# Mamba-2 block with gated MLP, then ternary-weight squared-ReLU feed-forward

A Trainium2 kernel in Tile, and a series of changes to it. Each change is traced through the code, then its result is given.

The kernel handles 4096 rows in 16 groups of 256, and each group passes through `stage_in`, `stage_ssm`, `stage_mlp` and `stage_ffn` in the same loop step. Weights are loaded once into `const`, and in step 0 `prepare_ffn_weights` quantizes `wfc` and `wproj` in place and folds the low-rank update into `wfc`. TensorE does the projections, transposes and chunked state-space products into eight PSUM banks split over the tags `mm`, `tr` and `sd`; ScalarE, VectorE and GpSimd do the elementwise work and write its results to SBUF. The convolution tail and the recurrent state pass between groups through `halo[0]` and `state[0]`. The framework derives all semaphores from tile accesses, and a tile waits at its first write until a slot of its tag is released.

## The inputs

The reference program's inputs, by name, type and shape:

~~~text
L0_attn_hidden_states: float32 [4, 1024, 256]
L0_attn_norm_w: float32 [256]
L0_attn_in_proj_w: float32 [1288, 256]
L0_attn_conv_w: float32 [768, 4]
L0_attn_conv_b: float32 [768]
L0_attn_dt_bias: float32 [8]
L0_attn_A_log: float32 [8]
L0_attn_D: float32 [8]
L0_attn_ssm_norm_w: float32 [512]
L0_attn_out_proj_w: float32 [256, 512]
L0_attn_post_norm_w: float32 [256]
L0_attn_gate_w: float32 [704, 256]
L0_attn_up_w: float32 [704, 256]
L0_attn_down_w: float32 [256, 704]
L0_ffn_fast_b: float32 [16, 16]
L0_ffn_w_fc: float32 [1024, 256]
L0_ffn_w_proj: float32 [256, 1024]
L0_ffn_u: float32 [1024, 16]
L0_ffn_v: float32 [16, 256]
L0_ffn_gate: float32 []
~~~

## The kernel

This version passes the check below.

~~~python
from contextlib import ExitStack
import concourse.bass as bass
import concourse.tile as tile
from concourse import mybir
from concourse.masks import make_identity
from concourse._compat import with_exitstack
F32 = mybir.dt.float32
AF = mybir.ActivationFunctionType
ALU = mybir.AluOpType
PSUM = bass.MemoryType.PSUM
P = 128
B, L, DM = 4, 1024, 256
DI, NS, NH, HD, KC = 512, 128, 8, 64, 4
CONV = DI + 2 * NS
NX = CONV // P
NZ = DI // P
INTER = 704
HID = 1024
NHID = HID // P
RANK = 16
NK = DM // P
GT = 256
NJ = GT // P
EPS = 1e-6
LN_EPS = 1e-5
ICH = [(i, min(P, INTER - i)) for i in range(0, INTER, P)]
NI = len(ICH)
@with_exitstack
def mamba_mlp_then_bitlinear_ffn(
    ctx: ExitStack,
    tc: tile.TileContext,
    x,
    norm_w,
    in_wT,
    conv_w,
    conv_b,
    dt_bias,
    A_log,
    D,
    ssm_w,
    out_wT,
    post_w,
    gate_wT,
    up_wT,
    down_wT,
    fast_bT,
    fc_wT,
    proj_wT,
    uT,
    v,
    lora_gate,
    out,
):
    nc = tc.nc
    const = ctx.enter_context(tc.tile_pool(name="const", bufs=1))
    io = ctx.enter_context(tc.tile_pool(name="io", bufs=3))
    w2 = ctx.enter_context(tc.tile_pool(name="w2", bufs=2))
    w3 = ctx.enter_context(tc.tile_pool(name="w3", bufs=3))
    sm = ctx.enter_context(tc.tile_pool(name="sm", bufs=3))
    ps_mm = ctx.enter_context(tc.tile_pool(name="ps_mm", bufs=3, space=PSUM))
    ps_tr = ctx.enter_context(tc.tile_pool(name="ps_tr", bufs=2, space=PSUM))
    ps_sd = ctx.enter_context(tc.tile_pool(name="ps_sd", bufs=3, space=PSUM))
    def mm_tile(name):
        return ps_mm.tile([P, 512], F32, tag="mm", name=name)
    def tr_tile(name):
        return ps_tr.tile([P, 512], F32, tag="tr", name=name)
    def sd_tile(name):
        return ps_sd.tile([P, 512], F32, tag="sd", name=name)
    ident = const.tile([P, P], F32, name="ident")
    make_identity(nc, ident)
    ones = const.tile([P, P], F32, name="ones")
    nc.gpsimd.memset(ones, 1.0)
    upto = const.tile([P, P], F32, name="upto")
    nc.gpsimd.affine_select(
        out=upto, in_=ones, compare_op=ALU.is_ge, fill=0.0, base=0,
        pattern=[[1, P]], channel_multiplier=-1,
    )
    after = const.tile([P, P], F32, name="after")
    nc.gpsimd.affine_select(
        out=after, in_=ones, compare_op=ALU.is_gt, fill=0.0, base=0,
        pattern=[[-1, P]], channel_multiplier=1,
    )
    eps_t = const.tile([P, 1], F32, name="eps_t")
    nc.gpsimd.memset(eps_t, EPS)
    ln_eps_t = const.tile([P, 1], F32, name="ln_eps_t")
    nc.gpsimd.memset(ln_eps_t, LN_EPS)
    def load(src, shape, name, eng=None):
        t = const.tile(shape, F32, name=name)
        (eng or nc.gpsimd).dma_start(t, src)
        return t
    win = const.tile([P, NK, DI + CONV + NH], F32, name="win")
    in_v = in_wT.rearrange("(k p) c -> p k c", p=P)
    norm_s = load(norm_w, [P, NK], "norm_s")
    nc.gpsimd.dma_start(win[:, :, DI:], in_v[:, :, DI:])
    nc.gpsimd.dma_start(win[:, :, :DI], in_v[:, :, :DI])
    cw = load(conv_w, [P, NX, KC], "cw")
    cb = load(conv_b, [P, NX], "cb")
    dtb = load(dt_bias.partition_broadcast(P), [P, NH], "dtb")
    alog = load(A_log.partition_broadcast(P), [P, NH], "alog")
    d_bc = load(D.partition_broadcast(P), [P, NH], "d_bc")
    ssm_s = load(ssm_w, [P, NZ], "ssm_s")
    post_s = load(post_w, [P, NK], "post_s")
    wout = load(out_wT.rearrange("(k p) m -> p k m", p=P), [P, NZ, DM], "wout")
    wgate = load(gate_wT.rearrange("(k p) c -> p k c", p=P), [P, NK, INTER], "wgate")
    wup = load(up_wT.rearrange("(k p) c -> p k c", p=P), [P, NK, INTER], "wup")
    wdown = const.tile([P, NI, DM], F32, name="wdown")
    n_full = INTER // P
    nc.gpsimd.dma_start(
        wdown[:, :n_full, :], down_wT[: n_full * P, :].rearrange("(k p) m -> p k m", p=P)
    )
    if INTER % P:
        nc.gpsimd.dma_start(wdown[: INTER % P, n_full, :], down_wT[n_full * P :, :])
    wfc = load(fc_wT.rearrange("(k p) c -> p k c", p=P), [P, NK, HID], "wfc")
    wproj = load(proj_wT.rearrange("(k p) m -> p k m", p=P), [P, NHID, DM], "wproj")
    u_sb = load(uT, [RANK, HID], "u_sb")
    v_sb = load(v, [RANK, DM], "v_sb")
    fb_sb = load(fast_bT, [RANK, RANK], "fb_sb")
    gate_bc = load(lora_gate.partition_broadcast(P), [P, 1], "gate_bc")
    a_exp = const.tile([P, NH], F32, name="a_exp")
    nc.scalar.activation(a_exp, alog, AF.Exp)
    a_neg = const.tile([P, NH], F32, name="a_neg")
    nc.vector.tensor_scalar_mul(a_neg, a_exp, -1.0)
    def quantize(w, nk, width, name):
        n_in = nk * P
        scale = w2.tile([P, HID], F32, tag="q_scale", name=f"{name}_scale", bufs=1)
        step = min(512, width)
        for c0 in range(0, width, step):
            ps = mm_tile(f"{name}_sum_{c0}")
            for k in range(nk):
                ab = w3.tile([P, 512], F32, tag="m", name=f"{name}_abs_{c0}_{k}")
                nc.scalar.activation(ab[:, :step], w[:, k, c0 : c0 + step], AF.Abs)
                nc.tensor.matmul(
                    ps[:, :step], ones, ab[:, :step], start=(k == 0), stop=(k == nk - 1)
                )
            nc.vector.tensor_scalar(
                scale[:, c0 : c0 + step], ps[:, :step], 1.0 / n_in, 1e-5, ALU.mult, ALU.max
            )
        for c0 in range(0, width, step):
            sc = scale[:, c0 : c0 + step]
            half = w2.tile([P, 512], F32, tag="xs", name=f"{name}_half_{c0}")
            nc.vector.tensor_scalar_mul(half[:, :step], sc, 0.5)
            nhalf = w2.tile([P, 512], F32, tag="xw", name=f"{name}_nhalf_{c0}")
            nc.vector.tensor_scalar_mul(nhalf[:, :step], sc, -0.5)
            for k in range(nk):
                wk = w[:, k, c0 : c0 + step]
                hi = w2.tile([P, 512], F32, tag="xdt", name=f"{name}_hi_{c0}_{k}")
                lo = w2.tile([P, 512], F32, tag="xd", name=f"{name}_lo_{c0}_{k}")
                nc.vector.tensor_tensor(hi[:, :step], wk, half[:, :step], ALU.is_gt)
                nc.vector.tensor_tensor(lo[:, :step], wk, nhalf[:, :step], ALU.is_lt)
                nc.gpsimd.tensor_tensor(hi[:, :step], hi[:, :step], lo[:, :step], ALU.subtract)
                nc.gpsimd.tensor_tensor(hi[:, :step], hi[:, :step], wk, ALU.subtract)
                nc.gpsimd.tensor_tensor(hi[:, :step], hi[:, :step], wk, ALU.add)
                nc.gpsimd.tensor_tensor(wk, hi[:, :step], sc, ALU.mult)
    def prepare_ffn_weights():
        quantize(wfc, NK, HID, "fc")
        quantize(wproj, NHID, DM, "proj")
        pv = mm_tile("pv")
        nc.tensor.matmul(pv[:RANK, :DM], fb_sb, v_sb, start=True, stop=True)
        fv = const.tile([RANK, DM], F32, name="fv")
        nc.vector.tensor_copy(fv, pv[:RANK, :DM])
        for k in range(NK):
            for c0 in range(0, HID, 512):
                pl = mm_tile(f"pl_{k}_{c0}")
                nc.tensor.matmul(
                    pl, fv[:, k * P : (k + 1) * P], u_sb[:, c0 : c0 + 512], start=True, stop=True
                )
                nc.vector.scalar_tensor_tensor(
                    wfc[:, k, c0 : c0 + 512], pl, gate_bc, wfc[:, k, c0 : c0 + 512],
                    ALU.mult, ALU.add,
                )
    def inv_sqrt(src, n, scale, eps, name):
        std = sm.tile([P, NJ], F32, tag="std", name=f"std_{name}")
        nc.scalar.activation(std[:, :n], src, AF.Sqrt, bias=eps, scale=scale)
        inv = sm.tile([P, NJ], F32, tag="inv", name=f"inv_{name}", bufs=6)
        nc.vector.reciprocal(inv[:, :n], std[:, :n])
        return inv
    def sum_squares(src, dst, width, name):
        junk = w2.tile([P, 512], F32, tag="junk", name=f"junk_{name}")
        nc.scalar.activation(junk[:, :width], src, AF.Square, accum_out=dst)
    def to_channels(src_of, scale, name):
        tiles = [src_of(j) for j in range(NJ)]
        t_sb = w3.tile([P, NK, GT], F32, tag="chan", name=f"chan_{name}", bufs=4)
        for k in range(NK):
            pt = tr_tile(f"pt_{name}_{k}")
            for j in range(NJ):
                nc.tensor.transpose(
                    pt[:, j * P : (j + 1) * P], tiles[j][:, k * P : (k + 1) * P], ident
                )
            if scale is None:
                nc.scalar.copy(t_sb[:, k, :], pt[:, :GT])
            else:
                nc.vector.tensor_scalar_mul(t_sb[:, k, :], pt[:, :GT], scale[:, k : k + 1])
        return t_sb
    def rms_to_channels(src, scale, name):
        ssq = sm.tile([P, NJ], F32, tag="ssq", name=f"ssq_{name}")
        for j in range(NJ):
            sum_squares(src[:, j, :], ssq[:, j : j + 1], DM, f"{name}_{j}")
        inv = inv_sqrt(ssq, NJ, 1.0 / DM, eps_t, name)
        def normed(j):
            t = w3.tile([P, DM], F32, tag="normed", name=f"normed_{name}_{j}", bufs=4)
            nc.gpsimd.tensor_scalar(t, src[:, j, :], inv[:, j : j + 1], None, ALU.mult)
            return t
        return to_channels(normed, scale, name)
    def layernorm(src, dst_of, name):
        mv = sm.tile([P, NJ, 2], F32, tag="mv", name=f"mv_{name}")
        for j in range(NJ):
            st = sm.tile([P, 6], F32, tag="bn", name=f"bn_{name}_{j}")
            nc.vector.bn_stats(st, src[:, j, :])
            nc.vector.bn_aggr(mv[:, j, :], st)
        inv = inv_sqrt(mv[:, :, 1], NJ, 1.0, ln_eps_t, name)
        for j in range(NJ):
            nc.vector.tensor_scalar(
                dst_of(j), src[:, j, :], mv[:, j, 0:1], inv[:, j : j + 1],
                ALU.subtract, ALU.mult,
            )
    x_v = x.rearrange("(g j p) d -> g p j d", p=P, j=NJ)
    out_v = out.rearrange("(g j p) d -> g p j d", p=P, j=NJ)
    halo = [None]
    state = [None]
    def stage_in(g):
        first = g % (L // GT) == 0
        xg = io.tile([P, NJ, DM], F32, tag="xg", name=f"xg_{g}", bufs=4)
        nc.sync.dma_start(xg, x_v[g])
        hT = rms_to_channels(xg, norm_s, f"in_{g}")
        pd = mm_tile(f"pd_{g}")
        for j in range(NJ):
            for k in range(NK):
                nc.tensor.matmul(
                    pd[:, j * NH : (j + 1) * NH], hT[:, k, j * P : (j + 1) * P],
                    win[:, k, DI + CONV :], start=(k == 0), stop=(k == NK - 1),
                )
        W = NJ * NH
        def small(tag, width=W, bufs=2):
            return sm.tile([P, width], F32, tag=tag, name=f"{tag}_{g}", bufs=bufs)
        raw_dt = small("raw_dt")
        nc.vector.tensor_tensor(
            raw_dt.rearrange("p (j h) -> p j h", h=NH),
            pd[:, :W].rearrange("p (j h) -> p j h", h=NH),
            dtb.unsqueeze(1).to_broadcast([P, NJ, NH]), ALU.add,
        )
        mag = small("mag")
        nc.vector.scalar_tensor_tensor(mag, raw_dt, -1.0, raw_dt, ALU.mult, ALU.max)
        e = small("e")
        nc.scalar.activation(e, mag, AF.Exp, scale=-1.0)
        one_e = small("one_e")
        nc.vector.tensor_scalar_add(one_e, e, 1.0)
        ln_e = small("ln_e")
        nc.scalar.activation(ln_e, one_e, AF.Ln)
        den = small("den")
        nc.vector.tensor_scalar_add(den, one_e, -1.0)
        tiny = small("tiny")
        nc.vector.tensor_single_scalar(tiny, den, 0.0, ALU.is_equal)
        nc.vector.tensor_tensor(den, den, tiny, ALU.add)
        nc.vector.tensor_tensor(ln_e, ln_e, tiny, ALU.add)
        nc.vector.reciprocal(den, den)
        nc.vector.tensor_tensor(ln_e, ln_e, den, ALU.mult)
        nc.vector.tensor_tensor(ln_e, ln_e, e, ALU.mult)
        dt = small("dt", bufs=3)
        nc.vector.scalar_tensor_tensor(dt, raw_dt, 0.0, ln_e, ALU.max, ALU.add)
        a = small("a", bufs=3)
        nc.vector.tensor_tensor(
            a.rearrange("p (j h) -> p j h", h=NH), dt.rearrange("p (j h) -> p j h", h=NH),
            a_neg.unsqueeze(1).to_broadcast([P, NJ, NH]), ALU.mult,
        )
        pa = mm_tile(f"pa_{g}")
        for i, m in enumerate((upto, after, ones)):
            nc.tensor.matmul(pa[:, i * W : (i + 1) * W], m, a, start=True, stop=True)
        dec = small("dec", 3 * W, bufs=3)
        nc.scalar.activation(dec, pa[:, : 3 * W], AF.Exp)
        zs = w2.tile([P, NJ, DI], F32, tag="zs", name=f"zs_{g}")
        for j in range(NJ):
            pz = mm_tile(f"pz_{g}_{j}")
            for k in range(NK):
                nc.tensor.matmul(
                    pz, hT[:, k, j * P : (j + 1) * P], win[:, k, :DI],
                    start=(k == 0), stop=(k == NK - 1),
                )
            nc.scalar.activation(zs[:, j, :], pz, AF.Silu)
        xbc = w2.tile([P, NX, GT], F32, tag="xbc", name=f"xbc_{g}")
        new_halo = sm.tile([P, NX, KC - 1], F32, tag="halo", name=f"halo_{g}", bufs=2)
        for c in range(NX):
            pc = mm_tile(f"pc_{g}_{c}")
            for k in range(NK):
                nc.tensor.matmul(
                    pc[:, :GT], win[:, k, DI + c * P : DI + (c + 1) * P], hT[:, k, :],
                    start=(k == 0), stop=(k == NK - 1),
                )
            raw = w3.tile([P, KC - 1 + GT], F32, tag="raw", name=f"raw_{g}_{c}")
            if first:
                nc.gpsimd.memset(raw[:, : KC - 1], 0.0)
            else:
                nc.gpsimd.tensor_copy(raw[:, : KC - 1], halo[0][:, c, :])
            nc.scalar.copy(raw[:, KC - 1 :], pc[:, :GT])
            nc.gpsimd.tensor_copy(new_halo[:, c, :], raw[:, GT:])
            acc = w3.tile([P, GT], F32, tag="acc", name=f"acc_{g}_{c}")
            nc.vector.tensor_scalar_mul(acc, raw[:, :GT], cw[:, c, 0:1])
            for k in range(1, KC):
                nc.vector.scalar_tensor_tensor(
                    acc, raw[:, k : k + GT], cw[:, c, k : k + 1], acc, ALU.mult, ALU.add
                )
            nc.scalar.activation(xbc[:, c, :], acc, AF.Silu, bias=cb[:, c : c + 1])
        halo[0] = new_halo
        return xg, zs, xbc, dt, a, dec
    def stage_ssm(g, xg, zs, xbc, dt, a, dec):
        W = NJ * NH
        per_batch = L // P
        gated = w2.tile([P, NJ, DI], F32, tag="gated", name=f"gated_{g}")
        ssq = sm.tile([P, NJ], F32, tag="ssq_y", name=f"ssq_y_{g}")
        def heads(ap):
            return ap.rearrange("p (h d) -> p h d", d=HD)
        def by_head(ap):
            return ap.unsqueeze(2).to_broadcast([P, NH, HD])
        for j in range(NJ):
            n = f"{g}_{j}"
            chunk = (g * NJ + j) % per_batch
            js = slice(j * P, (j + 1) * P)
            jh = slice(j * NH, (j + 1) * NH)
            bT, cT = xbc[:, NZ, js], xbc[:, NZ + 1, js]
            px = tr_tile(f"px_{n}")
            for i in range(NZ):
                nc.tensor.transpose(px[:, i * P : (i + 1) * P], xbc[:, i, js], ident)
            xs = w2.tile([P, DI], F32, tag="xs", name=f"xs_{n}")
            nc.scalar.copy(xs, px)
            xdt = w2.tile([P, DI], F32, tag="xdt", name=f"xdt_{n}")
            nc.vector.tensor_tensor(heads(xdt), heads(xs), by_head(dt[:, jh]), ALU.mult)
            xd = w2.tile([P, DI], F32, tag="xd", name=f"xd_{n}")
            nc.gpsimd.tensor_tensor(heads(xd), heads(xs), by_head(d_bc), ALU.mult)
            pg = sd_tile(f"pg_{n}")
            nc.tensor.matmul(pg[:, :P], bT, cT, start=True, stop=True)
            bc = w2.tile([P, P], F32, tag="bc", name=f"bc_{n}")
            nc.vector.tensor_tensor(bc, pg[:, :P], upto, ALU.mult)
            py = sd_tile(f"py_{n}")
            HH = NH // 2
            for half in range(2):
                au = w2.tile([P, HH, P], F32, tag="au", name=f"au_{n}_{half}")
                ah = a[:, j * NH + half * HH : j * NH + (half + 1) * HH]
                nc.gpsimd.tensor_tensor(
                    au, upto.unsqueeze(1).to_broadcast([P, HH, P]),
                    ah.unsqueeze(2).to_broadcast([P, HH, P]), ALU.mult,
                )
                pe = sd_tile(f"pe_{n}_{half}")
                nc.tensor.matmul(
                    pe, after, au.rearrange("p h t -> p (h t)"), start=True, stop=True
                )
                m = w3.tile([P, HH, P], F32, tag="m", name=f"m_{n}_{half}")
                nc.scalar.activation(m.rearrange("p h t -> p (h t)"), pe, AF.Exp)
                nc.vector.tensor_tensor(
                    m, m, bc.unsqueeze(1).to_broadcast([P, HH, P]), ALU.mult
                )
                for i in range(HH):
                    hs = slice((half * HH + i) * HD, (half * HH + i + 1) * HD)
                    nc.tensor.matmul(py[:, hs], m[:, i, :], xdt[:, hs], start=True, stop=True)
            y = gated[:, j, :]
            if chunk == 0:
                nc.vector.tensor_tensor(y, py, xd, ALU.add)
            else:
                pi = sd_tile(f"pi_{n}")
                nc.tensor.matmul(pi, cT, state[0], start=True, stop=True)
                nc.vector.tensor_tensor(heads(y), heads(pi), by_head(dec[:, jh]), ALU.mult)
                nc.vector.tensor_tensor(y, py, y, ALU.add)
                nc.gpsimd.tensor_tensor(y, y, xd, ALU.add)
            if chunk < per_batch - 1:
                pb = tr_tile(f"pb_{n}")
                nc.tensor.transpose(pb[:, :P], bT, ident)
                b_sb = w2.tile([P, NS], F32, tag="b_sb", name=f"b_sb_{n}")
                nc.scalar.copy(b_sb, pb[:, :P])
                xw = w2.tile([P, DI], F32, tag="xw", name=f"xw_{n}")
                nc.gpsimd.tensor_tensor(
                    heads(xw), heads(xdt), by_head(dec[:, W + j * NH : W + (j + 1) * NH]),
                    ALU.mult,
                )
                pst = sd_tile(f"pst_{n}")
                nc.tensor.matmul(pst, b_sb, xw, start=True, stop=True)
                new = w3.tile([P, DI], F32, tag="state", name=f"state_{n}")
                if chunk == 0:
                    nc.vector.tensor_copy(new, pst)
                else:
                    nc.gpsimd.tensor_tensor(
                        heads(new), heads(state[0]),
                        by_head(dec[:, 2 * W + j * NH : 2 * W + (j + 1) * NH]), ALU.mult,
                    )
                    nc.vector.tensor_tensor(new, pst, new, ALU.add)
                state[0] = new
            nc.gpsimd.tensor_tensor(y, y, zs[:, j, :], ALU.mult)
            sum_squares(y, ssq[:, j : j + 1], DI, f"y_{n}")
        inv = inv_sqrt(ssq, NJ, 1.0 / DI, eps_t, f"y_{g}")
        x1 = w2.tile([P, NJ, DM], F32, tag="x1", name=f"x1_{g}")
        for j in range(NJ):
            pt = tr_tile(f"pt_y_{g}_{j}")
            for i in range(NZ):
                nc.tensor.transpose(
                    pt[:, i * P : (i + 1) * P], gated[:, j, i * P : (i + 1) * P], ident
                )
            gT = w2.tile([P, NZ, P], F32, tag="gT", name=f"gT_{g}_{j}")
            nc.vector.tensor_tensor(
                gT, pt.rearrange("p (i t) -> p i t", t=P),
                ssm_s.unsqueeze(2).to_broadcast([P, NZ, P]), ALU.mult,
            )
            po = mm_tile(f"po_{g}_{j}")
            for i in range(NZ):
                nc.tensor.matmul(
                    po[:, :DM], gT[:, i, :], wout[:, i, :], start=(i == 0), stop=(i == NZ - 1)
                )
            nc.vector.scalar_tensor_tensor(
                x1[:, j, :], po[:, :DM], inv[:, j : j + 1], xg[:, j, :], ALU.mult, ALU.add
            )
        return x1
    def stage_mlp(g, xg, x1):
        h2T = rms_to_channels(x1, post_s, f"mlp_{g}")
        nc.gpsimd.tensor_tensor(xg, xg, x1, ALU.add)
        act = w2.tile([P, NI, GT], F32, tag="act", name=f"act_{g}")
        for i, (c0, m) in enumerate(ICH):
            pgt = mm_tile(f"pgt_{g}_{i}")
            pup = mm_tile(f"pup_{g}_{i}")
            for ps, w in ((pgt, wgate), (pup, wup)):
                for k in range(NK):
                    nc.tensor.matmul(
                        ps[:m, :GT], w[:, k, c0 : c0 + m], h2T[:, k, :],
                        start=(k == 0), stop=(k == NK - 1),
                    )
            sg = w2.tile([P, GT], F32, tag="sg", name=f"sg_{g}_{i}")
            nc.scalar.activation(sg[:m], pgt[:m, :GT], AF.Silu)
            nc.vector.tensor_tensor(act[:m, i, :], pup[:m, :GT], sg[:m], ALU.mult)
        for j in range(NJ):
            pdn = mm_tile(f"pdn_{g}_{j}")
            for i, (c0, m) in enumerate(ICH):
                nc.tensor.matmul(
                    pdn[:, :DM], act[:m, i, j * P : (j + 1) * P], wdown[:m, i, :],
                    start=(i == 0), stop=(i == NI - 1),
                )
            nc.vector.tensor_tensor(xg[:, j, :], pdn[:, :DM], xg[:, j, :], ALU.add)
        yg = w2.tile([P, NJ, DM], F32, tag="yg", name=f"yg_{g}")
        layernorm(xg, lambda j: yg[:, j, :], f"ln1_{g}")
        return yg
    def stage_ffn(g, yg):
        yT = to_channels(lambda j: yg[:, j, :], None, f"ffn_{g}")
        r = w2.tile([P, NHID, GT], F32, tag="r", name=f"r_{g}")
        for i in range(NHID):
            pf = mm_tile(f"pf_{g}_{i}")
            for k in range(NK):
                nc.tensor.matmul(
                    pf[:, :GT], wfc[:, k, i * P : (i + 1) * P], yT[:, k, :],
                    start=(k == 0), stop=(k == NK - 1),
                )
            rl = w2.tile([P, GT], F32, tag="rl", name=f"rl_{g}_{i}")
            nc.scalar.activation(rl, pf[:, :GT], AF.Relu)
            nc.gpsimd.tensor_tensor(r[:, i, :], rl, rl, ALU.mult)
        for j in range(NJ):
            pp = mm_tile(f"pp_{g}_{j}")
            for i in range(NHID):
                nc.tensor.matmul(
                    pp[:, :DM], r[:, i, j * P : (j + 1) * P], wproj[:, i, :],
                    start=(i == 0), stop=(i == NHID - 1),
                )
            nc.vector.tensor_tensor(yg[:, j, :], pp[:, :DM], yg[:, j, :], ALU.add)
        og = io.tile([P, NJ, DM], F32, tag="og", name=f"og_{g}", bufs=2)
        layernorm(yg, lambda j: og[:, j, :], f"ln2_{g}")
        nc.sync.dma_start(out_v[g], og)
    n_groups = B * L // GT
    after_in, after_ssm, after_mlp = {}, {}, {}
    for step in range(n_groups):
        if step < n_groups:
            after_in[step] = stage_in(step)
        if step == 0:
            prepare_ffn_weights()
        g = step
        if 0 <= g < n_groups:
            got = after_in.pop(g)
            after_ssm[g] = (got[0], stage_ssm(g, *got))
        g = step
        if 0 <= g < n_groups:
            after_mlp[g] = stage_mlp(g, *after_ssm.pop(g))
        g = step
        if 0 <= g < n_groups:
            stage_ffn(g, after_mlp.pop(g))
def kernel(**inputs):
    import numpy as np
    import concourse.bacc as bacc
    from concourse.bass_utils import run_bass_kernel_spmd
    def given(name):
        return np.asarray(inputs[name])
    def transposed(name):
        return np.ascontiguousarray(given(name).T)
    def by_partition(name):
        a = given(name)
        a = a.reshape(a.shape[0] // P, P, -1).transpose(1, 0, 2)
        return np.ascontiguousarray(a.reshape(P, a.shape[1], -1))
    laid = {
        "x": given("L0_attn_hidden_states").reshape(B * L, DM),
        "norm_w": by_partition("L0_attn_norm_w")[:, :, 0],
        "in_wT": transposed("L0_attn_in_proj_w"),
        "conv_w": by_partition("L0_attn_conv_w"),
        "conv_b": by_partition("L0_attn_conv_b")[:, :, 0],
        "dt_bias": given("L0_attn_dt_bias"),
        "A_log": given("L0_attn_A_log"),
        "D": given("L0_attn_D"),
        "ssm_w": by_partition("L0_attn_ssm_norm_w")[:, :, 0],
        "out_wT": transposed("L0_attn_out_proj_w"),
        "post_w": by_partition("L0_attn_post_norm_w")[:, :, 0],
        "gate_wT": transposed("L0_attn_gate_w"),
        "up_wT": transposed("L0_attn_up_w"),
        "down_wT": transposed("L0_attn_down_w"),
        "fast_bT": transposed("L0_ffn_fast_b"),
        "fc_wT": transposed("L0_ffn_w_fc"),
        "proj_wT": transposed("L0_ffn_w_proj"),
        "uT": transposed("L0_ffn_u"),
        "v": given("L0_ffn_v"),
        "lora_gate": given("L0_ffn_gate").reshape(1),
    }
    nc = bacc.Bacc("TRN2", target_bir_lowering=False, num_devices=1)
    arrays, args = {}, []
    for name, a in laid.items():
        a = np.ascontiguousarray(a)
        arrays[f"in_{name}"] = a
        args.append(
            nc.dram_tensor(f"in_{name}", a.shape, mybir.dt.from_np(a.dtype), kind="ExternalInput").ap()
        )
    args.append(nc.dram_tensor("out", (B * L, DM), F32, kind="ExternalOutput").ap())
    with tile.TileContext(nc) as tc:
        mamba_mlp_then_bitlinear_ffn(tc, *args)
    r = run_bass_kernel_spmd(nc, [arrays], core_ids=[0])
    return r.results[0]["out"].reshape(B, L, DM)
~~~

## The check

Each version is built for the chip and then run in the instruction-level simulator with its race detector on. The run must end, and the outputs must be finite and agree with the reference within bounds. A version can fail by a data race (a PSUM bank conflict among them), a semaphore race, a deadlock, NaN or inf, wrong values, a read of memory that it has not written, or a refusal by the build. The simulator fills memory that was never written with NaN and refuses most reads of bytes that still belong to an earlier tile. Tile gives a tile its slot at its first write; tiles of one tag take their slots in the order in which the code first writes them, while other ready work may be reordered; a deadlock over slots is found when the kernel is built.

## Change 1, to the kernel above

~~~diff
--- before.py
+++ after.py
@@ -127,7 +127,7 @@
         for c0 in range(0, width, step):
             ps = mm_tile(f"{name}_sum_{c0}")
             for k in range(nk):
-                ab = w3.tile([P, 512], F32, tag="m", name=f"{name}_abs_{c0}_{k}")
+                ab = w3.tile([P, 512], F32, tag="q_abs", name=f"{name}_abs_{c0}_{k}", bufs=2)
                 nc.scalar.activation(ab[:, :step], w[:, k, c0 : c0 + step], AF.Abs)
                 nc.tensor.matmul(
                     ps[:, :step], ones, ab[:, :step], start=(k == 0), stop=(k == nk - 1)
~~~

The |w| tiles `ab` in `quantize` move from the tag `m` in `w3`, which `stage_ssm` also uses, to a new tag `q_abs` with two slots. Two things are to be checked: whether SBUF has room for the two `q_abs` slots beside every existing tag, and whether each `ab` slot is rewritten only after the `ones` matmul that reads it has finished.

Padded to 32 bytes per partition, the existing tiles take 56,928 bytes in `const`, 12,288 in `io`, 104,448 in `w2`, 30,816 in `w3` and 2,720 in `sm`, together 207,200. The tag `m` keeps three slots of 2,048 bytes for `stage_ssm`, so `q_abs` adds its full 2 × 2,048 = 4,096. The sum is 211,296 bytes, or 206.3 KiB. The Trainium skill's page "SBUF — State Buffer" gives about 208 KiB usable per partition, so both slots fit.

`quantize` makes 2 × 2 = 4 `ab` tiles for `fc` and 1 × 8 = 8 for `proj`. Each is written by one `AF.Abs` activation and read by one matmul with `ones`, over the same `:step` columns. The third `ab` needs the first one's slot, which is released only after that matmul has finished. The matmul needs its own `ab`, `ones` and `ps`, and waits for no later `ab`. No value is overwritten before it is read, and no wait closes a circle.

Verdict: it passes the check.

Result: the version passed the check.

## Change 2, to the kernel above

~~~diff
--- before.py
+++ after.py
@@ -467,10 +467,10 @@
         if 0 <= g < n_groups:
             got = after_in.pop(g)
             after_ssm[g] = (got[0], stage_ssm(g, *got))
-        g = step
+        g = step - 2
         if 0 <= g < n_groups:
             after_mlp[g] = stage_mlp(g, *after_ssm.pop(g))
-        g = step
+        g = step - 3
         if 0 <= g < n_groups:
             stage_ffn(g, after_mlp.pop(g))
 def kernel(**inputs):
~~~

The change runs `stage_mlp` two steps and `stage_ffn` three steps behind `stage_in` and `stage_ssm`, and leaves the loop at `range(n_groups)`. Two things are to be checked: whether `stage_ffn` runs for every group so that all of `out` is written, and whether the two slots of `x1` can serve the groups waiting between `stage_ssm` and `stage_mlp`.

`n_groups` is 4 * 1024 // 256 = 16, so `step` runs from 0 to 15. `stage_ffn` takes `g = step - 3`, which ends at 12, and its `nc.sync.dma_start(out_v[g], og)` is the only line that writes `out`. `stage_mlp` ends at group 13. Groups 14 and 15 remain in `after_ssm` and group 13 in `after_mlp`. Rows 13 * 256 = 3328 to 4095, which are batch 3 from position 256 on, are never stored. The simulator fills memory that was never written with NaN; a chip would lack these 768 rows of results too.

In step s, `stage_ssm(s)` first writes its `x1` while groups s - 2 and s - 1 hold the two slots. The reads of group s - 2 are two `sum_squares`, two `normed` multiplies and `nc.gpsimd.tensor_tensor(xg, xg, x1, ALU.add)`. None needs the new `x1`, so the scheduler can place them ahead of it, and two slots serve. The three unwritten groups make the output non-finite.

Verdict: it produces NaN or inf.

Result: the version produced NaN or inf.

~~~text
output 0 (4, 1024, 256): relative error nan (under 2e-2 is asked for); farthest at (3, 256, 0): nan for 0.25674405694007874; 196608 of 1048576 elements are not finite
~~~

## Change 3, to the kernel above

This one passes the check and is taken as given; some later changes start from it.

~~~diff
--- before.py
+++ after.py
@@ -458,19 +458,19 @@
         nc.sync.dma_start(out_v[g], og)
     n_groups = B * L // GT
     after_in, after_ssm, after_mlp = {}, {}, {}
-    for step in range(n_groups):
+    for step in range(n_groups + 3):
         if step < n_groups:
             after_in[step] = stage_in(step)
         if step == 0:
             prepare_ffn_weights()
-        g = step
+        g = step - 1
         if 0 <= g < n_groups:
             got = after_in.pop(g)
             after_ssm[g] = (got[0], stage_ssm(g, *got))
-        g = step
+        g = step - 2
         if 0 <= g < n_groups:
             after_mlp[g] = stage_mlp(g, *after_ssm.pop(g))
-        g = step
+        g = step - 3
         if 0 <= g < n_groups:
             stage_ffn(g, after_mlp.pop(g))
 def kernel(**inputs):
@@ -516,7 +516,7 @@
             nc.dram_tensor(f"in_{name}", a.shape, mybir.dt.from_np(a.dtype), kind="ExternalInput").ap()
         )
     args.append(nc.dram_tensor("out", (B * L, DM), F32, kind="ExternalOutput").ap())
-    with tile.TileContext(nc) as tc:
+    with tile.TileContext(nc, linearize=True) as tc:
         mamba_mlp_then_bitlinear_ffn(tc, *args)
     r = run_bass_kernel_spmd(nc, [arrays], core_ids=[0])
     return r.results[0]["out"].reshape(B, L, DM)
~~~

## Change 4, to the kernel above

~~~diff
--- before.py
+++ after.py
@@ -137,9 +137,9 @@
             )
         for c0 in range(0, width, step):
             sc = scale[:, c0 : c0 + step]
-            half = w2.tile([P, 512], F32, tag="xs", name=f"{name}_half_{c0}")
+            half = w2.tile([P, 512], F32, tag="q_half", name=f"{name}_half_{c0}", bufs=1)
             nc.vector.tensor_scalar_mul(half[:, :step], sc, 0.5)
-            nhalf = w2.tile([P, 512], F32, tag="xw", name=f"{name}_nhalf_{c0}")
+            nhalf = w2.tile([P, 512], F32, tag="q_nhalf", name=f"{name}_nhalf_{c0}", bufs=1)
             nc.vector.tensor_scalar_mul(nhalf[:, :step], sc, -0.5)
             for k in range(nk):
                 wk = w[:, k, c0 : c0 + step]
~~~

In `quantize`, `half` and `nhalf` leave the tags `xs` and `xw` for new one-slot tags, `q_half` and `q_nhalf`. Two things are to be checked: whether SBUF has room for both new slots while `xs` and `xw` keep theirs, and whether each single slot is released by the comparisons of one `c0` before the next `c0` must write it.

The tiles of the kernel, padded to 32 bytes per partition, sum to 207,200 bytes over `const`, `io`, `w2`, `w3` and `sm`. `xs` and `xw` still serve `stage_ssm` with `[P, DI]` tiles of 2,048 bytes, two slots each, so nothing is saved there. `q_half` and `q_nhalf` add 2,048 each, which gives 211,296 bytes, or 206.3 KiB. The Trainium skill's page "SBUF — State Buffer" leaves about 208 KiB per partition, so the build finds room.

Each new tag carries three tiles: `fc` at `c0` 0 and 512, and `proj` at `c0` 0. `half` is read only by the `ALU.is_gt` comparisons of its own `c0`, `nhalf` only by the `ALU.is_lt` ones, two per `c0` for `fc` and eight for `proj`. All of them stand in the code before the next `c0` writes the slot. They wait for `wk`, `sc`-derived values and slots of `xdt` and `xd`, which GpSimd frees as it finishes earlier `k`. No comparison waits for a later `half` or `nhalf`, so each slot is released in turn.

Verdict: it passes the check.

Result: the version passed the check.

## Change 5, on top of change 3

~~~diff
--- before.py
+++ after.py
@@ -516,7 +516,7 @@
             nc.dram_tensor(f"in_{name}", a.shape, mybir.dt.from_np(a.dtype), kind="ExternalInput").ap()
         )
     args.append(nc.dram_tensor("out", (B * L, DM), F32, kind="ExternalOutput").ap())
-    with tile.TileContext(nc, linearize=True) as tc:
+    with tile.TileContext(nc) as tc:
         mamba_mlp_then_bitlinear_ffn(tc, *args)
     r = run_bass_kernel_spmd(nc, [arrays], core_ids=[0])
     return r.results[0]["out"].reshape(B, L, DM)
~~~

The change drops `linearize=True`, so the staggered four-stage loop is again open to reordering by the scheduler. Two things are to be checked: whether the order of first writes within each shared tag lets every slot of `x1`, `yg` and the PSUM tags be released without a cycle, and whether `halo[0]` and `state[0]` still reach each consumer with the preceding group's values.

Step s calls `stage_in(s)`, `stage_ssm(s - 1)`, `stage_mlp(s - 2)` and `stage_ffn(s - 3)`. `x1` of s - 1 takes the slot of s - 3, last read by `stage_mlp` in step s - 1; `yg` of s - 2 takes that of s - 4, last read by `stage_ffn` in step s - 1. `zs` and `xbc` of s follow s - 2, consumed in step s - 1; `xg` of s follows s - 4, consumed in step s - 2. PSUM tiles stay inside their stage, with, in code order, at most two of three live in `mm`, one of two in `tr` and two of three in `sd`. Every last reader precedes the next first write in the code, so code order meets all waits and no cycle exists.

`halo[0]` and `state[0]` are rebound as the code is traced, in group order, so each consumer names its predecessor's tile, and data dependences hold under reordering. `halo` of s reuses s - 2, last read in `stage_in(s - 1)`; a new `state` reuses the slot of the third `state` tile before it, last read in the chunk after the one that made it, so at least two chunks earlier. All 19 steps together store 16 groups.

Verdict: it passes the check.

Result: the version passed the check.

## Change 6, on top of change 3

~~~diff
--- before.py
+++ after.py
@@ -463,7 +463,7 @@
             after_in[step] = stage_in(step)
         if step == 0:
             prepare_ffn_weights()
-        g = step - 1
+        g = step
         if 0 <= g < n_groups:
             got = after_in.pop(g)
             after_ssm[g] = (got[0], stage_ssm(g, *got))
~~~

Under `linearize=True`, `stage_ssm` moves into the same step as its `stage_in`, while `stage_mlp` and `stage_ffn` keep lags of two and three. Two things are to be checked: whether a slot of `x1` is free when `stage_ssm(step)` first writes it ahead of `stage_mlp(step - 2)`, and whether the four `xg` slots cover every group not yet through `stage_mlp`.

Step 0 runs `stage_ssm(0)` and step 1 runs `stage_ssm(1)`; each writes one `x1`, and the tag has two slots. Every read of group 0's `x1` is in `stage_mlp(0)`, which `g = step - 2` puts in step 2; those of group 1 are in step 3. In step 2 the code calls `stage_in(2)`, then `stage_ssm(2)`, then `stage_mlp(0)`. `stage_ssm(2)` reaches its `nc.vector.scalar_tensor_tensor` into `x1[:, j, :]` with j = 0, the first write of a third tile, and 2 of 2 slots are held.

Group 0's slot is released only by the reads in `stage_mlp(0)`. With `linearize=True` these keep their place behind the write. The write waits for the slot, the slot waits for `stage_mlp(0)`, and `stage_mlp(0)` waits its turn behind the write. The circle is closed.

`xg` of group g lives from step g to step g + 2, so three are live at once, and `stage_in(s)` reuses the slot of s - 4, finished in step s - 2. The four slots are enough; `x1` blocks the kernel.

Verdict: it deadlocks.

Result: the version deadlocked.

~~~text
DeadlockException: Deadlock detected!
Tile x1_2_1156 (needed by I-1169, InstTensorScalarPtr from kernel.py::404) is waiting for a slot of tag 'x1' of pool 'w2' (bufs=2); all of that tag's slots are held by x1_0_568, x1_1_862.
If the tiles on a line above must be live at the same time, raise bufs= for their tag or give some of them another tag.
  line 519, in kernel: with tile.TileContext(nc, linearize=True) as tc:
~~~

## Change 7, on top of change 4

~~~diff
--- before.py
+++ after.py
@@ -127,7 +127,7 @@
         for c0 in range(0, width, step):
             ps = mm_tile(f"{name}_sum_{c0}")
             for k in range(nk):
-                ab = w3.tile([P, 512], F32, tag="m", name=f"{name}_abs_{c0}_{k}")
+                ab = w3.tile([P, 512], F32, tag="q_abs", name=f"{name}_abs_{c0}_{k}", bufs=2)
                 nc.scalar.activation(ab[:, :step], w[:, k, c0 : c0 + step], AF.Abs)
                 nc.tensor.matmul(
                     ps[:, :step], ones, ab[:, :step], start=(k == 0), stop=(k == nk - 1)
@@ -458,7 +458,7 @@
         nc.sync.dma_start(out_v[g], og)
     n_groups = B * L // GT
     after_in, after_ssm, after_mlp = {}, {}, {}
-    for step in range(n_groups):
+    for step in range(n_groups + 3):
         if step < n_groups:
             after_in[step] = stage_in(step)
         if step == 0:
@@ -467,10 +467,10 @@
         if 0 <= g < n_groups:
             got = after_in.pop(g)
             after_ssm[g] = (got[0], stage_ssm(g, *got))
-        g = step
+        g = step - 2
         if 0 <= g < n_groups:
             after_mlp[g] = stage_mlp(g, *after_ssm.pop(g))
-        g = step
+        g = step - 3
         if 0 <= g < n_groups:
             stage_ffn(g, after_mlp.pop(g))
 def kernel(**inputs):
~~~

The change gives `ab` its own two-slot tag `q_abs`, extends the loop by three steps, and delays `stage_mlp` by two steps and `stage_ffn` by three. Two things are to be checked: whether SBUF holds `q_abs` together with `q_half`, `q_nhalf` and all older tags, and whether `x1`'s two slots can be released in time with `stage_mlp` two groups behind `stage_ssm`.

The code opens its SBUF pools in the order `const`, `io`, `w2`, `w3`, `sm`. Padded to 32 bytes per partition, `const` takes 56,928 bytes and `io` 12,288. `w2` takes 104,448 plus 2,048 each for `q_half` and `q_nhalf`, or 108,544. `w3` takes 30,816 plus 2 × 2,048 for `q_abs`, or 34,912, since `m` keeps three slots for `stage_ssm`. These four sum to 212,672. The Trainium skill's page "SBUF — State Buffer" takes 16 KiB of scratch from 224, leaving 208 KiB, or 212,992 bytes. No more than 320 bytes remain, and `sm` needs 2,720 for its 17 tags. The total of 215,392 exceeds those 212,992, and the build stops at `sm`.

`x1` is no second fault. Group s - 2 is read by two `sum_squares`, two `normed` multiplies and one GpSimd add in `stage_mlp(s - 2)`. None depends on the `x1` that `stage_ssm(s)` writes, and without linearization the scheduler can place them before that write, so its two slots would serve. The space for `sm` alone decides.

Verdict: the build refuses it.

Result: the version was refused by the build.

~~~text
ValueError: Not enough space for pool "sm" with 2.65625 kb per partition, max_allocated=0 in MemoryType.SB. There was 0.15625 kb per partition left
  Pool allocated at kernel.py:59
  line 520, in kernel: mamba_mlp_then_bitlinear_ffn(tc, *args)
~~~
